# Decoder layer: latent attention, gated cross step, routed experts

A Trainium2 kernel in raw Bass, and a series of changes to it. Each change is traced through the code, then its result is given.

`plan` builds one list, `steps`, and the program of each engine but the sync engine walks it and runs its own branch for each step, so those engines share one order but meet only through semaphores. The sync engine loads the weights, the tensor engine fills PSUM banks handed out by `ring`, and the scalar and vector engines empty them, with `bank_filled` and `bank_emptied` counting both sides. Attention goes head by head: scores, an exponential on the scalar engine, `normalise` on the vector engine, transposes into `ps_pt`, a copy into `probsT`, then the product with `kv`. The next tiles' normalisation and latents, and the cross, gating and routing steps, are placed between heads. Large regions such as `reg_r` and `reg_t` are reused by several phases, and token rows are scattered to `expert_rows` by indirect DMA and gathered back after the experts.

## The inputs

The reference program's inputs, by name, type and shape:

~~~text
x: float32 [4, 256, 256]
fside_BxS2xS2_0: float32 [4, 256, 256]
ctx_1024: float32 [4, 256, 128]
L0_attn_w_kv_a: float32 [256, 320]
L0_attn_q_a_gamma: float32 [192]
L0_attn_w_qb: float32 [192, 3072]
L0_attn_kv_a_gamma: float32 [64]
L0_attn_w_kvb: float32 [64, 4096]
L0_attn_w_o: float32 [2048, 256]
L0_ffn_router_w: float32 [32, 256]
L0_ffn_e_bias: float32 [32]
L0_ffn_W_gate: float32 [32, 256, 128]
L0_ffn_W_up: float32 [32, 256, 128]
L0_ffn_W_down: float32 [32, 128, 256]
L0_ffn_shared_gate: float32 [256, 256]
L0_ffn_shared_up: float32 [256, 256]
L0_ffn_shared_down: float32 [256, 256]
~~~

## The kernel

This version passes the check below. Parts that the changes do not touch are left out, as marked.

~~~python
from contextlib import ExitStack
import concourse.bass as bass
from concourse import mybir
ALU = mybir.AluOpType
ACT = mybir.ActivationFunctionType
AX = mybir.AxisListType
F32 = mybir.dt.float32
BF16 = mybir.dt.bfloat16
U32 = mybir.dt.uint32
P = 128
B, S, D = 4, 256, 256
NT = B * S // P
NJ = S // P
KD = D // P
NH, DN, DR, DV, QL, KL = 16, 128, 64, 128, 192, 64
DQK = KL + DR
HC = 4
GH = 4
NHU = B * NH
E, TOPK, NG, TKG = 32, 4, 8, 3
EG = E // NG
CAP = 40
SLOTS = E * CAP
NS = SLOTS // P
XG = 4
NG_E = E // XG
XR = 64
I = 128
WE = 2 * KD * I + D
SM_SCALE = 1.0 / float(DN + DR) ** 0.5
EPS_LN, EPS_RMS, EPS_Q, QMAX = 1e-5, 1e-6, 1e-6, 127.0
ROUND = 12582912.0
NOSLOT = 4096.0
BANK_S, BANK_PT, BANK_O, BANK_Q, BANK_W = 0, 2, 3, 4, 5
NBANK = 8
NW = NBANK - BANK_W
C_ID, C_MASK, C_TRI, C_COS, C_SIN, C_I32, C_I8, C_SLOT0 = 0, 128, 256, 384, 512, 640, 672, 680
NCONST = 712
SLOTS_A, SLOTS_B, SLOTS_C = 9, 10, 5
NHOME = SLOTS_A + SLOTS_B + SLOTS_C
CROSS_AND_ROUTE = (
    ("x_stats", 0), ("x_norm", 2), ("x_T", 4), ("x_smooth", 2), ("x_scale", 1), ("x_back", 4), ("x_qscale", 1),
    ("x_round", 2), ("x_qT", 4), ("x_mm", 3), ("x_tanh", 1), ("x_gate", 1), ("x_smooth2", 2), ("x_scale2", 1),
    ("x_back2", 4), ("x_qscale2", 1), ("x_round2", 2), ("x_qT2", 4), ("x_mm2", 3), ("r_stats", 0), ("r_norm", 2),
    ("r_T", 4), ("r_logit", 3), ("r_groups", 1), ("r_best", 1), ("r_choose", 1), ("r_weights", 1), ("r_pos", 4),
    ("r_slots", 1)) + tuple((f"scatter{i}", 4) for i in range(NJ * TOPK))
def plan():
    places = [[] for _ in range(4 * NHU + 200)]
    steps = [("setup",), ("ln1_stats", 0), ("ln1_norm", 0), ("hT", 0), ("hT", 1), ("fused", 0), ("fused", 1),
             ("prepT", 0), ("latents", 0), ("prepT", 1), ("latents", 1), ("latT", 0), ("prepM", 0),
             ("prepT", 2), ("latT", 1), ("prepT", 3), ("prepT", 4), ("prepM", 1), ("prepT", 5), ("prepT", 6),
             ("prepM", 2), ("prepT", 7), ("ln1_stats", 1), ("ln1_norm", 1), ("prepM", 3)]
    for p, at in ((4, 0), (5, 3), (6, 9), (7, 13)):
        places[at].append(("prepT", 2 * p))
        places[at + 1].append(("prepT", 2 * p + 1))
        places[at + 3].append(("prepM", p))
    for b, at in ((1, 6), (2, 36), (3, 50)):
        if b > 1:
            places[at - 4].append(("ln1_stats", b))
            places[at - 2].append(("ln1_norm", b))
        for t in (2 * b, 2 * b + 1):
            for kind, gap in (("hT", 0), ("fused", 2), ("latents", 5), ("latT", 8)):
                places[at + gap].append((kind, t))
            at += 5
    units = [(NJ * b + j, c) for b in range(B) for c in range(NH // HC) for j in range(NJ)]
    ahead = 3
    for u in units[:ahead]:
        steps += [("q",) + u, ("rope",) + u, ("qT",) + u]
    for b in range(B):
        at = 4 * (NH * (b + 1) + 3) + 2 if b < B - 1 else 4 * NHU
        places[at].append(("y", 2 * b))
        places[at + 2].append(("y_add", 2 * b))
        places[at + 4].append(("y", 2 * b + 1))
        places[at + 5].append(("y_add", 2 * b + 1))
        at += 2
        at += 4
        for kind, gap in CROSS_AND_ROUTE:
            at += gap if b < B - 1 else min(gap, 2)
            places[at].append(("scatter", b, int(kind[-1])) if kind[:-1] == "scatter" else (kind, b))
        places[4 * (NH * b + (15 if b else 2)) + 3].append(("wx", b))
    places[4 * 5 + 1].append(("rwT",))
    for i in range(3):
        places[4 * (6 + i) + 1].append(("shT", i))
    steps += [("attention",)]
    for hn in range(NHU):
        steps.append(("scores", hn))
        steps += places[4 * hn]
# ... lines 88 to 122 left out
ITEMS = {
# ... lines 124 to 154 left out
def decoder_layer(nc, x, fside, ctx_w, w_kv_a, q_gamma, w_qb, kv_gamma, w_kvb, w_o, router_w, e_bias,
# ... lines 156 to 158 left out
    xp_dram = nc.dram_tensor("expert_rows", (SLOTS, D), F32, kind="Internal").ap()
    y_dram = nc.dram_tensor("expert_out", (E * XR, D), F32, kind="Internal").ap()
    with ExitStack() as stack:
        def sb(name, shape, dt=F32):
            return stack.enter_context(nc.sbuf_tensor(name, shape, dt))
        def sem(name):
            return stack.enter_context(nc.semaphore(name))
        psum = stack.enter_context(nc.psum_tensor("psum", [P, NBANK, 512], F32))
# ... lines 167 to 173 left out
        xres = sb("x_residual", [P, NT, D])
        neg_half = sb("neg_half", [P, 1])
        pos_half = sb("pos_half", [P, 1])
        gam_q = sb("gamma_q", [P, QL])
        gam_kv = sb("gamma_kv", [P, KL])
        bias_e = sb("e_bias", [P, E])
        w_mo = sb("w_folded_out", [P, NH // 2, D])
        fs = sb("fside", [P, B, 2, D])
        cx = sb("ctx", [P, B, 2, I])
        rwT = sb("router_wT", [P, KD, E])
        shT = sb("shared_wT", [P, 3, KD, D])
        reg_a = sb("region_a", [P, 6912])
        reg_b = sb("region_b", [P, 8192])
        reg_c = sb("region_c", [P, 4096])
        reg_g = sb("region_g", [P, 4096])
        reg_h = sb("region_h", [P, 4096])
        wq0 = reg_a[:, 0:NH * DN].rearrange("p (h m) -> p h m", h=NH)
        wkq = reg_a[:, 2048:6144].rearrange("p (h m) -> p h m", h=NH)
        wo = reg_b[:, 0:4096].rearrange("p (h d) -> p h d", h=NH)
        qT = reg_b[:, 4096:6144].rearrange("p (c h t) -> p c h t", c=2, h=HC)
        wf0 = reg_c[:, 0:2048].rearrange("p (h m) -> p h m", h=NH)
        wf1 = reg_c[0:64, 2048:4096].rearrange("p (h m) -> p h m", h=NH)
        oT = reg_g[:, :].rearrange("p (b i t) -> p b i t", b=2, i=NH // 2)
        xpT = reg_g[:, 0:KD * (SLOTS + XR - CAP)].rearrange("p (k s) -> p k s", k=KD)
        kv = reg_h[:, 0:1024].rearrange("p (t m) -> p t m", t=NT)
        kT = reg_h[:, 1024:2048].rearrange("p (b m) -> p b m", b=B)
        qn0 = reg_h[:, 2048:3072].rearrange("p (t m) -> p t m", t=NT)
# ... lines 201 to 203 left out
        def home(e):
            s = e % NHOME
            if s < SLOTS_A:
                r, o = reg_a, s * WE
            elif s < SLOTS_A + SLOTS_B:
                r, o = reg_b, (s - SLOTS_A) * WE
            else:
                r, o = reg_c, (s - SLOTS_A - SLOTS_B) * WE
            return r[:, o:o + WE]
        def gate_up_of(e):
            return home(e)[:, 0:2 * KD * I].rearrange("p (k m) -> p k m", k=KD)
        def down_of(e):
            return home(e)[:, 2 * KD * I:WE]
        reg_t = sb("region_t", [P, 3072])
        reg_r = sb("region_r", [P, 2048])
        wkva = reg_b[:, 6144:6784].rearrange("p (k n) -> p k n", k=KD)
        probs = reg_t[:, 0:1152].rearrange("p (u q) -> p u q", u=3)
        probsT = reg_t[:, 1152:2688].rearrange("p (u q) -> p u q", u=4)
        es = reg_t[:, 0:1024].rearrange("p (u q) -> p u q", u=2)
        act_s = reg_t[:, 1024:2048].rearrange("p (u k t) -> p u k t", u=2, k=2)
        th = reg_t[:, 2048:3072].rearrange("p (u q) -> p u q", u=4)
        hE = reg_r[:, 0:512].rearrange("p (u q) -> p u q", u=2)
        hET = reg_r[:, 512:1024].rearrange("p (u q) -> p u q", u=2)
        hn_f = reg_r[:, 0:512].rearrange("p (j d) -> p j d", j=NJ)
        hT_f = reg_r[:, 512:1024].rearrange("p (i m) -> p i m", i=2)
        wT = reg_g[:, 2048:3328].rearrange("p (i m) -> p i m", i=4)
        fused_s = reg_r[:, 1024:1344]
        sq = reg_r[:, 1408:1664]
        qn = reg_r[:, 1664:1664 + 2 * QL].rearrange("p (i m) -> p i m", i=2)
        qa = reg_r[:, 0:1024].rearrange("p (i d) -> p i d", i=4)
        gu = reg_r[:, 1024:2048].rearrange("p (i d) -> p i d", i=4)
        zeros = reg_g[:, 3584:4096]
        rw = reg_g[:, 3328:3584]
        ssq = sb("sum_squares", [P, NT, 2])
        rrms = sb("rrms", [P, NT, 2])
        weps = sb("rms_eps", [P, NT, 2])
        kr = sb("k_rope_tmp", [P, 2, DR])
        qs = sb("q_chunk", [P, 2, HC * DQK])
        qr = sb("q_rope_tmp", [P, 2, HC * DR])
        nmax = sb("neg_max", [P, NHU, 2])
        sums = sb("prob_sums", [P, NHU, NJ])
        rsum = sb("prob_rsums", [P, NHU, NJ])
        stats = sb("bn_stats", [P, 2, 6])
        mv = sb("mean_var", [P, 3, NT, 2])
# ... lines 248 to 253 left out
        wsT = sb("w_scaledT", [P, 512])
        rden = sb("rden", [P, B, 3])
        sm = sb("smooth", [P, B, 36])
        qb = sb("q_bf16", [P, 4, D], BF16)
        qTs = sb("qT_bf16", [P, 4, D], BF16)
        sbc = sb("scale_rows", [P, 2, D])
        h3 = sb("h_moe", [P, 2, NJ, D])
        h3T = sb("h_moeT", [P, B, KD, S])
        sc = sb("scores", [P, 3, NJ * E])
        reg_rt = sb("route", [P, 12 * NJ * E])
        rt = reg_rt[:, :].rearrange("p (i m) -> p i m", i=12)
        top = sb("top", [P, NJ, 8])
        topi = sb("top_index", [P, NJ, 8], U32)
        tif = sb("top_index_f32", [P, NJ, TOPK])
        oh = reg_t[:, 2688:2944]
        ohp = reg_rt[:, 3 * NJ * E:3 * NJ * E + 256]
        chosen = sb("chosen", [P, NT, E], BF16)
        slotf = sb("slot_f32", [P, 4, NJ * TOPK])
        scat = sb("slot_scatter", [P, NT, TOPK], U32)
        gath = sb("slot_gather", [P, NT, TOPK], U32)
        wtok = sb("token_weights", [P, NT, TOPK])
        h3T_flat = h3T[:].rearrange("p b k t -> p (b k t)")
        shw = h3T_flat[:, 0:1536].rearrange("p (i o d) -> p i o d", i=3, o=2)
        gbuf = reg_b[:, 0:2048].rearrange("p (n d) -> p n d", n=8)
        ld = {k: sem("ld_" + k) for k in ("consts", "x0", "x1", "x2", "x3", "wkva", "gam", "rope_cols", "fs", "cx", "rw", "sh", "bias")}
        ld_fold = [sem(f"ld_fold{i}") for i in range(2)]
        ld_experts = [sem(f"ld_experts{g}") for g in range(E // XG)]
# ... lines 281 to 294 left out
        block = stack.enter_context(nc.Block())
        def c_(o, n):
            return cst[:, o:o + n]
        ident = c_(C_ID, P)
        def bank(item):
            return psum[:, ring.at[item][0], :]
        def wait_empty(eng, item):
            k, before, _, _ = ring.at[item]
            if before:
                eng.wait_ge(bank_emptied[k], before)
        def wait_filled(eng, item):
            k, _, filled, _ = ring.at[item]
            eng.wait_ge(bank_filled[k], filled)
        def wait_emptied(eng, item):
            k, _, _, after = ring.at[item]
            eng.wait_ge(bank_emptied[k], after)
        def fills(ins, item):
            ins.then_inc(bank_filled[ring.at[item][0]], 1)
        def empties(ins, item):
            ins.then_inc(bank_emptied[ring.at[item][0]], 1)
        step_no = {}
        for step in steps:
            kind = "ln" if step[0] in ("ln1_stats", "x_stats", "r_stats") else step[0]
            step_no[step] = sum(1 for k in step_no.values() if k[0] == kind), kind
            step_no[step] = (kind, step_no[step][0])
        def nth(*step):
            return step_no[step][1]
        q_order = [step for step in steps if step[0] == "qT"]
        @block.sync
        def _(sp):
            def load_expert(e):
                s = ld_experts[e // XG]
                w = gate_up_of(e)
                sp.dma_start(w[:, :, 0:I], w_gate[e].rearrange("(k p) i -> p k i", p=P)).then_inc(s, 16)
                sp.dma_start(w[:, :, I:], w_up[e].rearrange("(k p) i -> p k i", p=P)).then_inc(s, 16)
                sp.dma_start(down_of(e), w_down[e]).then_inc(s, 16)
# ... lines 331 to 333 left out
            sp.dma_start(wkva[:], w_kv_a.rearrange("(k p) n -> p k n", p=P)).then_inc(ld["wkva"], 16)
            sp.dma_start(gam_q[:], q_gamma.partition_broadcast(P)).then_inc(ld["gam"], 16)
            sp.dma_start(gam_kv[:], kv_gamma.partition_broadcast(P)).then_inc(ld["gam"], 16)
            sp.dma_start(xres[:, 2:4, :], xt[1]).then_inc(ld["x1"], 16)
            wqh = w_qb.rearrange("p (h m) -> p h m", h=NH)
            kvh = w_kvb.rearrange("p (h m) -> p h m", h=NH)
            woh = w_o.rearrange("(h p) d -> p h d", p=P)
            for i in range(2):
                hs = slice(i * NH // 2, (i + 1) * NH // 2)
                sp.dma_start(wkq[0:KL, hs], kvh[:, hs]).then_inc(ld_fold[i], 16)
                sp.dma_start(wq0[:, hs], wqh[0:P, hs, 0:DN]).then_inc(ld_fold[i], 16)
                sp.dma_start(wkq[KL:P, hs, 0:DN], wqh[P:QL, hs, 0:DN]).then_inc(ld_fold[i], 16)
                sp.dma_start(wo[:, hs], woh[:, hs]).then_inc(ld_fold[i], 16)
            sp.dma_start(wf0[:, :, KL:], wqh[0:P, :, DN:]).then_inc(ld["rope_cols"], 16)
            sp.dma_start(wf1[:, :, KL:], wqh[P:QL, :, DN:]).then_inc(ld["rope_cols"], 16)
            sp.dma_start(xres[:, 4:6, :], xt[2]).then_inc(ld["x2"], 16)
            sp.dma_start(xres[:, 6:8, :], xt[3]).then_inc(ld["x3"], 16)
            sp.dma_start(fs[:], fside.rearrange("b (o p) d -> p b o d", p=P)).then_inc(ld["fs"], 16)
            sp.dma_start(cx[:], ctx_w.rearrange("b (o p) i -> p b o i", p=P)).then_inc(ld["cx"], 16)
            sp.dma_start(rw[0:E, :], router_w).then_inc(ld["rw"], 16)
            sp.dma_start(bias_e[:], e_bias.partition_broadcast(P)).then_inc(ld["bias"], 16)
            for i, w in enumerate((sh_gate, sh_up, sh_down)):
# ... lines 356 to 362 left out
            for e in range(SLOTS_A + 5):
                load_expert(e)
            wait_filled(sp, ("fused", NT - 1))
            for e in range(SLOTS_A + 8, SLOTS_A + SLOTS_B):
                load_expert(e)
            wait_filled(sp, q_order[-1])
            for e in range(SLOTS_A + SLOTS_B, NHOME):
                load_expert(e)
            sp.wait_ge(sg["scores_ready"], NHU)
            for e in range(SLOTS_A + 5, SLOTS_A + 8):
                load_expert(e)
            for b in range(B):
                sp.wait_ge(scattered[b], 16 * NJ * TOPK)
            for i in range(NS // 2):
                sp.dma_start(rows[:, 2 * i:2 * i + 2, :],
# ... lines 378 to 380 left out
            def store_outputs(i):
                wait_emptied(sp, ("dn", i))
                sp.dma_start(yv[:, 2 * i:2 * i + 2, :], ybuf[:, i % 3, :].rearrange("p (i d) -> p i d", i=2)
                             ).then_inc(y_stored[i], 16)
# ... lines 385 to 398 left out
        def _(pe):
            def mm(out_, lhsT, rhs, first=True, last=True):
                return nc.tensor.matmul(out_, lhsT, rhs, start=first, stop=last)
            def mm_halves(out_, lhsT, rhs, first=True, last=True):
                h = P // 2
                mm(out_[0:h], lhsT[:, 0:h], rhs, first, last)
                return mm(out_[h:P], lhsT[:, h:P], rhs, first, last)
            def turn(out_, in_, idn=None):
                return nc.tensor.transpose(out_, in_, ident if idn is None else idn)
            def bf(item):
                return bank(item).bitcast(BF16)
            for step in steps:
# ... lines 411 to 413 left out
                elif kind == "hT":
                    t, = a
                    pe.wait_ge(sg["h_ready"], nth("ln1_stats", t // NJ) + 1)
                    wait_empty(pe, step)
                    for k in range(KD):
# ... lines 419 to 430 left out
                elif kind == "latT":
                    t, = a
                    pe.wait_ge(sg["lat_ready"], t + 1)
                    wait_empty(pe, step)
                    turn(bank(step)[:, 0:P], qn[:, t % 2, 0:P])
                    turn(bank(step)[:, P:2 * P], kv[:, t, :])
                    fills(turn(bank(step)[0:64, 2 * P:3 * P], qn[:, t % 2, P:QL]), step)
                elif kind == "prepT":
                    h, = a
                    if h % (NH // 2) == 0:
                        pe.wait_ge(ld_fold[h // (NH // 2)], 16 * 4)
                    wait_empty(pe, step)
                    turn(bank(step)[:, 0:P], wq0[:, h, :])
# ... lines 444 to 480 left out
                elif kind == "scores":
# ... lines 482 to 496 left out
                    mm(o[:, P:3 * P], q[:, P:2 * P], kT[:, b, :], True, False)
                    mm(o[:, 2 * P:3 * P], id_bf[:], mask_bf[:], False, True).then_inc(sg["scores_ready"], 1)
                elif kind == "probsT":
                    hn, = a
                    pe.wait_ge(sg["probs_normed"], hn + 1)
                    if hn >= 1:
                        pe.wait_ge(sg["probsT_copied"], hn)
                    for i in range(3):
                        last = turn(ps_pt[:, i * P:(i + 1) * P], probs[:, hn % 3, i * P:(i + 1) * P])
                    last.then_inc(sg["probsT_done"], 1)
                elif kind == "pv":
                    pr, = a
                    b = pr // (NH // 2)
                    pe.wait_ge(sg["probsT_copied"], 2 * pr + 2)
                    if pr % 2 == 0 and pr:
                        pe.wait_ge(sg["heads_copied"], pr // 2)
# ... lines 513 to 516 left out
                    for i in range(2):
                        last = mm(ps_o[i * KL:(i + 1) * KL, c0 + P:c0 + S], kv[:, 2 * b + 1, 0:KL],
                                  probsT[:, (2 * pr + i) % 4, 2 * P:3 * P], False, True)
                    last.then_inc(sg["heads_done"], 1)
                elif kind == "tail":
                    pe.wait_ge(sg["exp_done"], NHU)
                    pe.wait_ge(sg["probsT_copied"], NHU)
                    pe.wait_ge(sg["heads_copied"], NHU // GH)
                elif kind == "y":
                    t, = a
                    pe.wait_ge(sg["heads_copied"], (NH // GH) * (t // NJ + 1))
                    wait_empty(pe, step)
                    for i in range(NH // 2):
# ... lines 530 to 548 left out
                elif kind == "rwT":
                    pe.wait_ge(ld["rw"], 16)
                    wait_empty(pe, step)
                    for k in range(KD):
# ... lines 553 to 564 left out
                elif kind == "x_T":
                    b, = a
                    item = ("xT", b)
                    pe.wait_ge(sg["h_ready"], nth("x_stats", b) + 1)
                    wait_empty(pe, item)
                    for k in range(KD):
# ... lines 571 to 649 left out
                elif kind == "r_T":
                    b, = a
                    item = ("h3T", b)
                    pe.wait_ge(sg["h_ready"], nth("r_stats", b) + 1)
                    wait_empty(pe, item)
                    for k in range(KD):
# ... lines 656 to 751 left out
        def _(act):
            def copy(out_, in_, scale=1.0):
                return nc.scalar.activation(out_, in_, ACT.Copy, scale=scale)
            for step in steps:
                kind, a = step[0], step[1:]
                if kind == "hT":
                    t, = a
                    wait_filled(act, step)
                    if t >= 2:
                        wait_filled(act, ("fused", t - 2))
                    empties(copy(hT_f[:, t % 2, :], bank(step)[:, 0:256]), step)
                elif kind == "fused":
                    t, = a
                    wait_filled(act, step)
                    if t >= 1:
                        act.wait_ge(sg["squares_ready"], t)
                        act.wait_ge(sg["lat_ready"], t)
                    nc.scalar.activation(sq[:, 0:QL], bank(step)[:, 0:QL], ACT.Square, scale=float(QL) ** -0.5,
                                         accum_out=ssq[:, t, 0:1])
                    nc.scalar.activation(sq[:, QL:QL + KL], bank(step)[:, QL:QL + KL], ACT.Square,
                                         scale=float(KL) ** -0.5, accum_out=ssq[:, t, 1:2]
                                         ).then_inc(sg["squares_ready"], 1)
                    empties(copy(fused_s, bank(step)[:, 0:QL + KL + DR]), step)
                elif kind == "latT":
                    t, = a
                    wait_filled(act, step)
                    copy(qn0[:, t, :], bank(step)[:, 0:P])
                    copy(kT[:, t // 2, (t % 2) * P:(t % 2 + 1) * P], bank(step)[:, P:2 * P])
                    empties(copy(qn1[:, t, :], bank(step)[0:64, 2 * P:3 * P]), step)
                elif kind == "prepT" and a[0] % 2 == 0:
                    h, = a
                    wait_filled(act, step)
                    if h >= 4:
                        wait_filled(act, ("prepM", h // 2 - 2))
                    empties(copy(wT[:, h % 4, :], bank(step)[:, 0:320]), step)
                elif kind == "q":
                    t, c = a
                    u = nth(*step)
                    wait_filled(act, step)
                    if u >= 2:
# ... lines 792 to 795 left out
                elif kind == "qT":
# ... lines 797 to 799 left out
                    C = (NH // HC) * b + c
                    if C >= 2:
                        act.wait_ge(sg["scores_ready"], HC * (C - 1))
                    empties(copy(qT[:, C % 2, :, (t % 2) * P:(t % 2 + 1) * P],
                                 bank(step).rearrange("p (h m) -> p h m", h=HC)), step)
                elif kind == "scores":
                    hn, = a
                    act.wait_ge(sg["max_ready"], hn + 1)
                    if hn >= 3:
                        act.wait_ge(sg["probsT_done"], hn - 2)
                    s = psum[:, BANK_S + hn % 2, :]
                    nc.scalar.activation(probs[:, hn % 3, 0:P], s[:, 0:P], ACT.Exp, bias=nmax[:, hn, 0:1],
                                         accum_out=sums[:, hn, 0:1])
                    nc.scalar.activation(probs[:, hn % 3, P:3 * P], s[:, P:3 * P], ACT.Exp, bias=nmax[:, hn, 1:2],
                                         accum_out=sums[:, hn, 1:2]).then_inc(sg["exp_done"], 1)
                elif kind == "pv" and a[0] % 2 == 1:
                    pr, = a
                    b, i0 = pr // (NH // 2), (pr % (NH // 2)) - 1
                    act.wait_ge(sg["heads_done"], pr + 1)
                    if b >= 2 and i0 == 0:
                        for j in range(NJ):
                            wait_filled(act, ("y", NJ * (b - 2) + j))
                    if b == 1 and i0 == 0:
                        act.wait_ge(sg["xp_zeroed"], 16 * (NS // 2))
                    copy(oT[:, b % 2, i0:i0 + 2, :].rearrange("p i t -> p (i t)"), ps_o
                         ).then_inc(sg["heads_copied"], 1)
                elif kind == "wx":
# ... lines 827 to 874 left out
                elif kind == "x_scale2":
                    b, = a
                    act.wait_ge(sg["smooth_ready2"], b + 1)
                    wait_filled(act, ("xs", b))
                    copy(xsT[:, 0:256], gu[:, 3, :], sm[:, b, 22:23]).then_inc(sg["scaledT_a"], 1)
                elif kind == "x_qscale2":
                    b, = a
# ... lines 882 to 941 left out
        def _(dve):
            v = nc.vector
            chain = [0]
            def link(ins):
                chain[0] += 1
                ins.then_inc(sg["dve_chain"], 1)
                dve.wait_ge(sg["dve_chain"], chain[0])
            def normalise(hn):
                dve.wait_ge(sg["exp_done"], hn + 1)
                link(v.reciprocal(rsum[:, hn, :], sums[:, hn, :]))
                pr = probs[:, hn % 3, :]
                v.tensor_scalar(pr[:, 0:P], pr[:, 0:P], rsum[:, hn, 0:1], None, ALU.mult)
                v.tensor_scalar(pr[:, P:3 * P], pr[:, P:3 * P], rsum[:, hn, 1:2], None, ALU.mult
                                ).then_inc(sg["probs_normed"], 1)
            def ln_stats(tag, b):
                for j in range(NJ):
                    link(v.bn_stats(stats[:, j, :], xres[:, NJ * b + j, :]))
                for j in range(NJ):
                    last = v.bn_aggr(mv[:, tag, NJ * b + j, :], stats[:, j, :])
                last.then_inc(sg["ln_stats"], 1)
            def ln_normalise(tag, b, i, dst):
                dve.wait_ge(sg["ln_rstd"], i + 1)
                for j in range(NJ):
                    t = NJ * b + j
                    last = v.tensor_scalar(dst(j), xres[:, t, :], mv[:, tag, t, 0:1], rstd[:, tag, t:t + 1],
                                           ALU.subtract, ALU.mult)
                last.then_inc(sg["h_ready"], 1)
            for step in steps:
                kind, a = step[0], step[1:]
                if kind == "setup":
                    v.memset(zeros, 0.0).then_inc(sg["zeros_ready"], 1)
                    link(v.memset(ones_bf[:], 1.0))
                elif kind == "ln1_stats":
                    b, = a
                    dve.wait_ge(ld[f"x{b}"], 16)
                    ln_stats(0, b)
                elif kind == "ln1_norm":
                    b, = a
                    if b >= 1:
                        for j in range(NJ):
                            wait_filled(dve, ("hT", NJ * (b - 1) + j))
                    ln_normalise(0, b, nth("ln1_stats", b), lambda j: hn_f[:, j, :])
                    if b == 0:
                        dve.wait_ge(ld["consts"], 16)
                        v.tensor_copy(id_bf[:], ident)
                        v.tensor_copy(mask_bf[:], c_(C_MASK, P))
                        v.tensor_copy(tri_bf[:], c_(C_TRI, P)).then_inc(sg["consts_ready"], 1)
                elif kind == "latents":
                    t, = a
                    if t == 0:
                        dve.wait_ge(ld["gam"], 32)
                    dve.wait_ge(sg["rms_ready"], t + 1)
                    wait_emptied(dve, ("fused", t))
                    if t >= 2:
                        wait_filled(dve, ("latT", t - 2))
                    v.scalar_tensor_tensor(qn[:, t % 2, :], fused_s[:, 0:QL], rrms[:, t, 0:1], gam_q[:],
                                           ALU.mult, ALU.mult)
                    v.scalar_tensor_tensor(kv[:, t, 0:KL], fused_s[:, QL:QL + KL], rrms[:, t, 1:2], gam_kv[:],
                                           ALU.mult, ALU.mult)
                    if t >= 1:
                        dve.wait_ge(sg["lat_ready"], t)
                    kp = fused_s[:, QL + KL:QL + KL + DR]
                    o = (t % NJ) * DR
                    v.tensor_tensor(kr[:, 0, :], kp, c_(C_COS + o, DR), ALU.mult)
                    link(v.tensor_tensor(kr[:, 1, :].rearrange("p (two x) -> p two x", two=2)[:, ::-1, :],
                                         kp.rearrange("p (two x) -> p two x", two=2),
                                         c_(C_SIN + o, DR).rearrange("p (two x) -> p two x", two=2), ALU.mult))
                    v.tensor_tensor(kv[:, t, KL:], kr[:, 0, :], kr[:, 1, :], ALU.add).then_inc(sg["lat_ready"], 1)
                elif kind == "prepT" and a[0] % 2 == 1:
                    h, = a
                    wait_filled(dve, step)
                    if h >= 4:
                        wait_filled(dve, ("prepM", h // 2 - 2))
                    empties(v.tensor_copy(wT[:, h % 4, :], bank(step)[:, 0:320]), step)
                elif kind == "prepM":
                    p, = a
                    wait_filled(dve, step)
                    pb = bank(step)
                    v.tensor_copy(wf0[:, 2 * p:2 * p + 2, 0:KL], pb[:, 0:128].rearrange("p (h m) -> p h m", h=2))
                    v.tensor_copy(wf1[:, 2 * p:2 * p + 2, 0:KL],
                                  pb[0:64, 128:256].rearrange("p (h m) -> p h m", h=2))
                    empties(v.tensor_copy(w_mo[:, p, :], pb[:, 256:512]), step)
                elif kind == "rope":
                    t, c = a
# ... lines 1026 to 1036 left out
                    v.tensor_tensor(qp, qp,
                                    c_(C_COS + o, DR).rearrange("p (o x) -> p o x", o=1).broadcast_to([P, HC, DR]),
                                    ALU.mult).then_inc(sg["rope_parts"], 1)
                elif kind == "scores":
# ... lines 1041 to 1043 left out
                    dve.wait_ge(sg["scores_ready"], hn + 1)
                    s = psum[:, BANK_S + hn % 2, :]
                    v.tensor_reduce(nmax[:, hn, 0:1], s[:, 0:P], AX.X, ALU.max, negate=True)
                    v.tensor_reduce(nmax[:, hn, 1:2], s[:, P:3 * P], AX.X, ALU.max, negate=True
                                    ).then_inc(sg["max_ready"], 1)
                elif kind == "probsT":
                    hn, = a
                    if hn == NHU - 2:
                        normalise(NHU - 1)
                    dve.wait_ge(sg["probsT_done"], hn + 1)
                    if hn >= 4:
                        dve.wait_ge(sg["heads_done"], hn // 2 - 1)
                    v.tensor_copy(probsT[:, hn % 4, :], ps_pt[:, 0:384]).then_inc(sg["probsT_copied"], 1)
                elif kind == "y_add":
                    t, = a
                    item = ("y", t)
                    wait_filled(dve, item)
                    empties(v.tensor_tensor(xres[:, t, :], bank(item)[:, 0:D], xres[:, t, :], ALU.add), item)
                    if t == NT - 1:
                        v.memset(xpT[:, :, SLOTS:], 0.0).then_inc(sg["padding_ready"], 1)
                elif kind == "wx":
                    b, = a
# ... lines 1066 to 1069 left out
                    link(v.tensor_reduce(rden[:, b, 2:3], cxT[:], AX.X, ALU.max, apply_absolute_value=True))
                    link(v.tensor_scalar(rden[:, b, :], rden[:, b, :], EPS_Q, None, ALU.max))
                    link(v.reciprocal(rden[:, b, :], rden[:, b, :]))
                elif kind == "x_stats":
# ... lines 1074 to 1176 left out
                elif kind == "r_norm":
                    b, = a
                    if b >= 2:
                        dve.wait_ge(scattered[b - 2], 16 * NJ * TOPK)
                        wait_filled(dve, ("h3T", b - 2))
                    ln_normalise(2, b, nth("r_stats", b), lambda j: h3[:, b % 2, j, :])
# ... lines 1183 to 1337 left out
        def _(pool):
            g = nc.gpsimd
            chain = [0]
            def link(ins):
                chain[0] += 1
                ins.then_inc(sg["pool_chain"], 1)
                pool.wait_ge(sg["pool_chain"], chain[0])
            for step in steps:
# ... lines 1346 to 1350 left out
                elif kind in ("ln1_stats", "x_stats", "r_stats"):
                    b, = a
                    tag = ("ln1_stats", "x_stats", "r_stats").index(kind)
                    tt = slice(NJ * b, NJ * (b + 1))
                    pool.wait_ge(sg["ln_stats"], nth(*step) + 1)
                    link(g.tensor_scalar(vtmp[:, tag, tt], mv[:, tag, tt, 1], EPS_LN, None, ALU.add))
                    g.tensor_tensor(rstd[:, tag, tt], vtmp[:, tag, tt], neg_half[:].broadcast_to([P, NJ]), ALU.pow
# ... lines 1358 to 1370 left out
                elif kind == "x_T":
                    b, = a
                    pool.wait_ge(sg["ratio_ready"], b + 1)
                    g.tensor_tensor(sm[:, b, 4:6], sm[:, b, 2:4], pos_half[:].broadcast_to([P, 2]), ALU.pow
                                    ).then_inc(sg["smooth_root"], 1)
                elif kind == "x_gate":
                    b, = a
                    pool.wait_ge(sg["ratio2_ready"], b + 1)
                    g.tensor_tensor(sm[:, b, 20:21], sm[:, b, 19:20], pos_half[:], ALU.pow
                                    ).then_inc(sg["smooth_root2"], 1)
                elif kind == "scatter":
                    b, i = a
                    if i == 0:
                        pool.wait_ge(sg["slots_ready"], b + 1)
                        if b == 0:
                            pool.wait_ge(sg["xp_zeroed"], 16 * (NS // 2))
                    j, k = i // TOPK, i % TOPK
                    g.indirect_dma_start(
                        out=xp_dram, out_offset=bass.IndirectOffsetOnAxis(ap=scat[:, NJ * b + j, k:k + 1], axis=0),
                        in_=h3[:, b % 2, j, :], in_offset=None, bounds_check=SLOTS - 1, oob_is_err=False
                    ).then_inc(scattered[b], 16)
                elif kind == "combine":
                    t, = a
                    if t == 0:
                        for i in range(NG_E):
                            pool.wait_ge(y_stored[i], 16)
                    if t >= 2:
                        pool.wait_ge(sg["combined"], t - 1)
                    for k in range(TOPK):
                        n = (t % 2) * TOPK + k
                        g.indirect_dma_start(
                            out=gbuf[:, n, :], out_offset=None, in_=y_dram,
                            in_offset=bass.IndirectOffsetOnAxis(ap=gath[:, t, k:k + 1], axis=0),
                            bounds_check=E * XR - 1, oob_is_err=False).then_inc(gathered[n], 16)
def shape_constants():
    import numpy as np
# ... lines 1407 to 1422 left out
_INS = ['x', 'fside_BxS2xS2_0', 'ctx_1024', 'L0_attn_w_kv_a', 'L0_attn_q_a_gamma', 'L0_attn_w_qb',
        'L0_attn_kv_a_gamma', 'L0_attn_w_kvb', 'L0_attn_w_o', 'L0_ffn_router_w', 'L0_ffn_e_bias', 'L0_ffn_W_gate',
        'L0_ffn_W_up', 'L0_ffn_W_down', 'L0_ffn_shared_gate', 'L0_ffn_shared_up', 'L0_ffn_shared_down']
def kernel(**inputs):
# ... lines 1427 to 1434 left out
    for name, a in given.items():
        arrays[f"in_{name}_dram"] = a
        args.append(nc.dram_tensor(f"in_{name}_dram", a.shape, _mybir.dt.from_np(a.dtype), kind="ExternalInput").ap())
    args.append(nc.dram_tensor("out_0_dram", (B, S, D), F32, kind="ExternalOutput").ap())
# ... lines 1439 to 1442 left out
~~~

## The check

Each version is built for the chip and then run in the instruction-level simulator with its race detector on. The run must end, and the outputs must be finite and agree with the reference within bounds. A version can fail by a data race (a PSUM bank conflict among them), a semaphore race, a deadlock, NaN or inf, wrong values, a read of memory that it has not written, or a refusal by the build. The simulator fills memory that was never written with NaN and refuses most reads of bytes that still belong to an earlier tile.

## Change 1, to the kernel above

This one passes the check and is taken as given; some later changes start from it.

~~~diff
--- before.py
+++ after.py
@@ -39,11 +39,11 @@
 SLOTS_A, SLOTS_B, SLOTS_C = 9, 10, 5
 NHOME = SLOTS_A + SLOTS_B + SLOTS_C
 CROSS_AND_ROUTE = (
-    ("x_stats", 0), ("x_norm", 2), ("x_T", 4), ("x_smooth", 2), ("x_scale", 1), ("x_back", 4), ("x_qscale", 1),
-    ("x_round", 2), ("x_qT", 4), ("x_mm", 3), ("x_tanh", 1), ("x_gate", 1), ("x_smooth2", 2), ("x_scale2", 1),
-    ("x_back2", 4), ("x_qscale2", 1), ("x_round2", 2), ("x_qT2", 4), ("x_mm2", 3), ("r_stats", 0), ("r_norm", 2),
-    ("r_T", 4), ("r_logit", 3), ("r_groups", 1), ("r_best", 1), ("r_choose", 1), ("r_weights", 1), ("r_pos", 4),
-    ("r_slots", 1)) + tuple((f"scatter{i}", 4) for i in range(NJ * TOPK))
+    ("x_stats", 0), ("x_norm", 2), ("x_T", 2), ("x_smooth", 3), ("x_scale", 1), ("x_back", 2), ("x_qscale", 3), ("x_round", 2),
+    ("x_qT", 2), ("x_mm", 3), ("x_tanh", 2), ("x_gate", 2), ("x_smooth2", 3), ("x_scale2", 1), ("x_back2", 2), ("x_qscale2", 2),
+    ("x_round2", 2), ("x_qT2", 2), ("x_mm2", 2), ("r_stats", 2), ("r_norm", 3), ("r_T", 2), ("r_logit", 2),
+    ("r_groups", 2), ("r_best", 1), ("r_choose", 2), ("r_weights", 2), ("r_pos", 1), ("r_slots", 1),
+    ("scatter0", 2), ("scatter1", 2), ("scatter2", 2), ("scatter3", 2))
 def plan():
     places = [[] for _ in range(4 * NHU + 200)]
     steps = [("setup",), ("ln1_stats", 0), ("ln1_norm", 0), ("hT", 0), ("hT", 1), ("fused", 0), ("fused", 1),
@@ -67,7 +67,7 @@
     for u in units[:ahead]:
         steps += [("q",) + u, ("rope",) + u, ("qT",) + u]
     for b in range(B):
-        at = 4 * (NH * (b + 1) + 3) + 2 if b < B - 1 else 4 * NHU
+        at = 4 * (NH * (b + 1) + 3) if b < B - 1 else 4 * NHU
         places[at].append(("y", 2 * b))
         places[at + 2].append(("y_add", 2 * b))
         places[at + 4].append(("y", 2 * b + 1))
@@ -180,6 +180,7 @@
         w_mo = sb("w_folded_out", [P, NH // 2, D])
         fs = sb("fside", [P, B, 2, D])
         cx = sb("ctx", [P, B, 2, I])
+        rw = sb("router_w", [P, D])
         rwT = sb("router_wT", [P, KD, E])
         shT = sb("shared_wT", [P, 3, KD, D])
         reg_a = sb("region_a", [P, 6912])
@@ -233,7 +234,6 @@
         qa = reg_r[:, 0:1024].rearrange("p (i d) -> p i d", i=4)
         gu = reg_r[:, 1024:2048].rearrange("p (i d) -> p i d", i=4)
         zeros = reg_g[:, 3584:4096]
-        rw = reg_g[:, 3328:3584]
         ssq = sb("sum_squares", [P, NT, 2])
         rrms = sb("rrms", [P, NT, 2])
         weps = sb("rms_eps", [P, NT, 2])
@@ -260,13 +260,12 @@
         h3 = sb("h_moe", [P, 2, NJ, D])
         h3T = sb("h_moeT", [P, B, KD, S])
         sc = sb("scores", [P, 3, NJ * E])
-        reg_rt = sb("route", [P, 12 * NJ * E])
-        rt = reg_rt[:, :].rearrange("p (i m) -> p i m", i=12)
+        rt = reg_r[:, 0:12 * NJ * E].rearrange("p (i m) -> p i m", i=12)
         top = sb("top", [P, NJ, 8])
         topi = sb("top_index", [P, NJ, 8], U32)
         tif = sb("top_index_f32", [P, NJ, TOPK])
-        oh = reg_t[:, 2688:2944]
-        ohp = reg_rt[:, 3 * NJ * E:3 * NJ * E + 256]
+        oh = reg_r[:, 768:1024]
+        ohp = reg_r[:, 1024:1280]
         chosen = sb("chosen", [P, NT, E], BF16)
         slotf = sb("slot_f32", [P, 4, NJ * TOPK])
         scat = sb("slot_scatter", [P, NT, TOPK], U32)
@@ -975,18 +974,16 @@
                     b, = a
                     dve.wait_ge(ld[f"x{b}"], 16)
                     ln_stats(0, b)
-                elif kind == "ln1_norm":
-                    b, = a
                     if b >= 1:
                         for j in range(NJ):
                             wait_filled(dve, ("hT", NJ * (b - 1) + j))
-                    ln_normalise(0, b, nth("ln1_stats", b), lambda j: hn_f[:, j, :])
+                    ln_normalise(0, b, nth(*step), lambda j: hn_f[:, j, :])
                     if b == 0:
                         dve.wait_ge(ld["consts"], 16)
                         v.tensor_copy(id_bf[:], ident)
                         v.tensor_copy(mask_bf[:], c_(C_MASK, P))
                         v.tensor_copy(tri_bf[:], c_(C_TRI, P)).then_inc(sg["consts_ready"], 1)
-                elif kind == "latents":
+                elif kind == "fused":
                     t, = a
                     if t == 0:
                         dve.wait_ge(ld["gam"], 32)
@@ -1384,11 +1381,12 @@
                         pool.wait_ge(sg["slots_ready"], b + 1)
                         if b == 0:
                             pool.wait_ge(sg["xp_zeroed"], 16 * (NS // 2))
-                    j, k = i // TOPK, i % TOPK
-                    g.indirect_dma_start(
-                        out=xp_dram, out_offset=bass.IndirectOffsetOnAxis(ap=scat[:, NJ * b + j, k:k + 1], axis=0),
-                        in_=h3[:, b % 2, j, :], in_offset=None, bounds_check=SLOTS - 1, oob_is_err=False
-                    ).then_inc(scattered[b], 16)
+                    for m in range(2):
+                        j, k = (2 * i + m) // TOPK, (2 * i + m) % TOPK
+                        g.indirect_dma_start(
+                            out=xp_dram, out_offset=bass.IndirectOffsetOnAxis(ap=scat[:, NJ * b + j, k:k + 1], axis=0),
+                            in_=h3[:, b % 2, j, :], in_offset=None, bounds_check=SLOTS - 1, oob_is_err=False
+                        ).then_inc(scattered[b], 16)
                 elif kind == "combine":
                     t, = a
                     if t == 0:
~~~

## Change 2, on top of change 1

~~~diff
--- before.py
+++ after.py
@@ -228,7 +228,6 @@
         hn_f = reg_r[:, 0:512].rearrange("p (j d) -> p j d", j=NJ)
         hT_f = reg_r[:, 512:1024].rearrange("p (i m) -> p i m", i=2)
         wT = reg_g[:, 2048:3328].rearrange("p (i m) -> p i m", i=4)
-        fused_s = reg_r[:, 1024:1344]
         sq = reg_r[:, 1408:1664]
         qn = reg_r[:, 1664:1664 + 2 * QL].rearrange("p (i m) -> p i m", i=2)
         qa = reg_r[:, 0:1024].rearrange("p (i d) -> p i d", i=4)
@@ -764,13 +763,11 @@
                     wait_filled(act, step)
                     if t >= 1:
                         act.wait_ge(sg["squares_ready"], t)
-                        act.wait_ge(sg["lat_ready"], t)
                     nc.scalar.activation(sq[:, 0:QL], bank(step)[:, 0:QL], ACT.Square, scale=float(QL) ** -0.5,
                                          accum_out=ssq[:, t, 0:1])
                     nc.scalar.activation(sq[:, QL:QL + KL], bank(step)[:, QL:QL + KL], ACT.Square,
                                          scale=float(KL) ** -0.5, accum_out=ssq[:, t, 1:2]
                                          ).then_inc(sg["squares_ready"], 1)
-                    empties(copy(fused_s, bank(step)[:, 0:QL + KL + DR]), step)
                 elif kind == "latT":
                     t, = a
                     wait_filled(act, step)
@@ -974,35 +971,37 @@
                     b, = a
                     dve.wait_ge(ld[f"x{b}"], 16)
                     ln_stats(0, b)
+                elif kind == "ln1_norm":
+                    b, = a
                     if b >= 1:
                         for j in range(NJ):
                             wait_filled(dve, ("hT", NJ * (b - 1) + j))
-                    ln_normalise(0, b, nth(*step), lambda j: hn_f[:, j, :])
+                    ln_normalise(0, b, nth("ln1_stats", b), lambda j: hn_f[:, j, :])
                     if b == 0:
                         dve.wait_ge(ld["consts"], 16)
                         v.tensor_copy(id_bf[:], ident)
                         v.tensor_copy(mask_bf[:], c_(C_MASK, P))
                         v.tensor_copy(tri_bf[:], c_(C_TRI, P)).then_inc(sg["consts_ready"], 1)
-                elif kind == "fused":
+                elif kind == "latents":
                     t, = a
                     if t == 0:
                         dve.wait_ge(ld["gam"], 32)
                     dve.wait_ge(sg["rms_ready"], t + 1)
-                    wait_emptied(dve, ("fused", t))
                     if t >= 2:
                         wait_filled(dve, ("latT", t - 2))
-                    v.scalar_tensor_tensor(qn[:, t % 2, :], fused_s[:, 0:QL], rrms[:, t, 0:1], gam_q[:],
+                    item = ("fused", t)
+                    pb = bank(item)
+                    v.scalar_tensor_tensor(qn[:, t % 2, :], pb[:, 0:QL], rrms[:, t, 0:1], gam_q[:], ALU.mult, ALU.mult)
+                    v.scalar_tensor_tensor(kv[:, t, 0:KL], pb[:, QL:QL + KL], rrms[:, t, 1:2], gam_kv[:],
                                            ALU.mult, ALU.mult)
-                    v.scalar_tensor_tensor(kv[:, t, 0:KL], fused_s[:, QL:QL + KL], rrms[:, t, 1:2], gam_kv[:],
-                                           ALU.mult, ALU.mult)
-                    if t >= 1:
-                        dve.wait_ge(sg["lat_ready"], t)
-                    kp = fused_s[:, QL + KL:QL + KL + DR]
+                    kp = pb[:, QL + KL:QL + KL + DR]
                     o = (t % NJ) * DR
                     v.tensor_tensor(kr[:, 0, :], kp, c_(C_COS + o, DR), ALU.mult)
-                    link(v.tensor_tensor(kr[:, 1, :].rearrange("p (two x) -> p two x", two=2)[:, ::-1, :],
-                                         kp.rearrange("p (two x) -> p two x", two=2),
-                                         c_(C_SIN + o, DR).rearrange("p (two x) -> p two x", two=2), ALU.mult))
+                    empties(v.tensor_tensor(kr[:, 1, :].rearrange("p (two x) -> p two x", two=2)[:, ::-1, :],
+                                            kp.rearrange("p (two x) -> p two x", two=2),
+                                            c_(C_SIN + o, DR).rearrange("p (two x) -> p two x", two=2), ALU.mult),
+                            item)
+                    wait_emptied(dve, item)
                     v.tensor_tensor(kv[:, t, KL:], kr[:, 0, :], kr[:, 1, :], ALU.add).then_inc(sg["lat_ready"], 1)
                 elif kind == "prepT" and a[0] % 2 == 1:
                     h, = a
~~~

The change drops `fused_s`, lets the vector engine read the `fused` PSUM bank directly and empty it at `latents`, and restores `ln1_norm` and `latents` as its steps. Two things are to be checked: whether the tensor engine can supply all that the vector engine awaits before `latents` while that bank stays unemptied, and whether `kr` is rewritten only after the previous tile's add has read it.

Between the fill of `("fused", 0)` and `("latents", 0)` the vector engine needs nothing more from the tensor engine, since its `prepT` branch takes only odd heads. `("latents", 0)` itself empties tile 0's bank. Before `("latents", 1)` it awaits `("prepT", 1)`, the second bank item after `("fused", 1)`. A ring of at least three banks lets that fill go ahead without the unemptied bank, and the banks from `BANK_W` on alone number 3, as `NW` says.

`kr` has a single copy that every tile rewrites. `wait_emptied(dve, item)` covers the two products into `kr`, but the add that reads them is issued after it and raises only `lat_ready`. The diff deletes the vector engine's `dve.wait_ge(sg["lat_ready"], t)`, and the scalar engine's squares no longer await `lat_ready` either. At tile 1 the waits left are the `prepT` fill and `rms_ready` at 2.

So tile 1's product into `kr[:, 0, :]` is unordered against tile 0's add. On a chip three vector instructions stand between, in a queue that the Trainium skill's "PSUM — Partial Sum Buffer" calls strict FIFO, but no wait orders the two, and the race detector asks for one.

Verdict: it fails with a data race.

Result: the version failed with a data race.

~~~text
RaceCondition: Single-core race (core 0)
WRITE(k_rope_tmp) without proper synchronization with prior op READ(k_rope_tmp) which is DVE instruction #16, but this WRITE is only synchronized with DVE instructions through #15.
Prior Instruction I-3422 : DVE TensorTensor wait:S[bank_emptied2]>=1 out=[dt.float32@region_h_set+64:[[4096, 128], [1, 64]]] in=[dt.float32@k_rope_tmp_set:[[128, 128], [1, 64]], dt.float32@k_rope_tmp_set+64:[[128, 128], [1, 64]]] op=AluOpType.add  update:S[lat_ready]++1
Current Instruction I-3428 : DVE TensorTensor out=[dt.float32@k_rope_tmp_set:[[128, 128], [1, 64]]] in=[dt.float32@psum_set+1792:[[4096, 128], [1, 64]], dt.float32@consts_set+448:[[712, 128], [1, 64]]] op=AluOpType.mult 
~~~

## Change 3, on top of change 1

~~~diff
--- before.py
+++ after.py
@@ -764,7 +764,6 @@
                     wait_filled(act, step)
                     if t >= 1:
                         act.wait_ge(sg["squares_ready"], t)
-                        act.wait_ge(sg["lat_ready"], t)
                     nc.scalar.activation(sq[:, 0:QL], bank(step)[:, 0:QL], ACT.Square, scale=float(QL) ** -0.5,
                                          accum_out=ssq[:, t, 0:1])
                     nc.scalar.activation(sq[:, QL:QL + KL], bank(step)[:, QL:QL + KL], ACT.Square,
@@ -974,16 +973,18 @@
                     b, = a
                     dve.wait_ge(ld[f"x{b}"], 16)
                     ln_stats(0, b)
+                elif kind == "ln1_norm":
+                    b, = a
                     if b >= 1:
                         for j in range(NJ):
                             wait_filled(dve, ("hT", NJ * (b - 1) + j))
-                    ln_normalise(0, b, nth(*step), lambda j: hn_f[:, j, :])
+                    ln_normalise(0, b, nth("ln1_stats", b), lambda j: hn_f[:, j, :])
                     if b == 0:
                         dve.wait_ge(ld["consts"], 16)
                         v.tensor_copy(id_bf[:], ident)
                         v.tensor_copy(mask_bf[:], c_(C_MASK, P))
                         v.tensor_copy(tri_bf[:], c_(C_TRI, P)).then_inc(sg["consts_ready"], 1)
-                elif kind == "fused":
+                elif kind == "latents":
                     t, = a
                     if t == 0:
                         dve.wait_ge(ld["gam"], 32)
~~~

The change returns the vector engine's normalisation and latent work to the `ln1_norm` and `latents` steps, and removes the scalar engine's wait on `lat_ready` at `fused`. Two things are to be checked: whether `ln_normalise` raises `h_ready` in the order that the `nth` counts assume, and whether the copy into `fused_s` for one tile follows every read of the previous tile's `fused_s`.

`nth("ln1_stats", b)` numbers all statistics steps in list order, and each `ln_normalise` raises `h_ready` once. The opening steps hold the pairs for blocks 0 and 1. `places` puts block 2's pair at 32 and 34, block 3's at 46 and 48, and the first `x_stats` at 82. Each `ln1_norm` comes before the next statistics step, so this order holds.

`fused_s` is one buffer, `reg_r[:, 1024:1344]`, and the list runs `("fused", 0), ("fused", 1), ("prepT", 0), ("latents", 0)`. At `("fused", 1)` the scalar engine now awaits its own bank's fill and `squares_ready` at 1. That increment sits on tile 0's second Square, issued before tile 0's `copy(fused_s, ...)`, and the copy raises only `bank_emptied`.

The deleted wait covered both hazards, because the vector engine raises `lat_ready` after `wait_emptied(dve, ("fused", 0))` and after its reads. Tile 1's copy now writes the same 320 columns unordered against tile 0's copy, the first conflict met. It is equally unordered against the reads at `("latents", 0)`, so tile 0's values can be overwritten unread.

Verdict: it fails with a data race.

Result: the version failed with a data race.

~~~text
RaceCondition: Single-core race (core 0)
WRITE(region_r) without proper synchronization with prior op WRITE(region_r) which is Activation instruction #5, but this WRITE is only synchronized with Activation instructions through #4.
Prior Instruction I-2535 : ACT Activation out=[dt.float32@region_r_set+1024:[[2048, 128], [1, 320]]] in=[dt.float32@psum_set+1024:[[4096, 128], [1, 320]], 0, 1, 0] func=ActivationFunctionType.Copy  update:S[bank_emptied2]++1
Current Instruction I-2540 : ACT Activation out=[dt.float32@region_r_set+1024:[[2048, 128], [1, 320]]] in=[dt.float32@psum_set+1536:[[4096, 128], [1, 320]], 0, 1, 0] func=ActivationFunctionType.Copy  update:S[bank_emptied3]++1
~~~

## Change 4, to the kernel above

~~~diff
--- before.py
+++ after.py
@@ -33,6 +33,7 @@
 NOSLOT = 4096.0
 BANK_S, BANK_PT, BANK_O, BANK_Q, BANK_W = 0, 2, 3, 4, 5
 NBANK = 8
+PT_DVE = 0
 NW = NBANK - BANK_W
 C_ID, C_MASK, C_TRI, C_COS, C_SIN, C_I32, C_I8, C_SLOT0 = 0, 128, 256, 384, 512, 640, 672, 680
 NCONST = 712
@@ -812,6 +813,12 @@
                                          accum_out=sums[:, hn, 0:1])
                     nc.scalar.activation(probs[:, hn % 3, P:3 * P], s[:, P:3 * P], ACT.Exp, bias=nmax[:, hn, 1:2],
                                          accum_out=sums[:, hn, 1:2]).then_inc(sg["exp_done"], 1)
+                elif kind == "probsT" and a[0] % 2 != PT_DVE:
+                    hn, = a
+                    act.wait_ge(sg["probsT_done"], hn + 1)
+                    if hn >= 4:
+                        act.wait_ge(sg["heads_done"], hn // 2 - 1)
+                    copy(probsT[:, hn % 4, :], ps_pt[:, 0:384]).then_inc(sg["probsT_copied"], 1)
                 elif kind == "pv" and a[0] % 2 == 1:
                     pr, = a
                     b, i0 = pr // (NH // 2), (pr % (NH // 2)) - 1
@@ -1050,10 +1057,11 @@
                     hn, = a
                     if hn == NHU - 2:
                         normalise(NHU - 1)
-                    dve.wait_ge(sg["probsT_done"], hn + 1)
-                    if hn >= 4:
-                        dve.wait_ge(sg["heads_done"], hn // 2 - 1)
-                    v.tensor_copy(probsT[:, hn % 4, :], ps_pt[:, 0:384]).then_inc(sg["probsT_copied"], 1)
+                    if hn % 2 == PT_DVE:
+                        dve.wait_ge(sg["probsT_done"], hn + 1)
+                        if hn >= 4:
+                            dve.wait_ge(sg["heads_done"], hn // 2 - 1)
+                        v.tensor_copy(probsT[:, hn % 4, :], ps_pt[:, 0:384]).then_inc(sg["probsT_copied"], 1)
                 elif kind == "y_add":
                     t, = a
                     item = ("y", t)
~~~

The change adds `PT_DVE` and splits the copies of `ps_pt` into `probsT`, leaving even heads on the vector engine and giving odd heads to the scalar engine. Two things are to be checked: whether `probsT_copied`, now raised by two engines, still counts heads in order, and whether the scalar engine's wait on `probsT_done` never depends on work that it issues later.

Both copy branches wait for `probsT_done` at `hn + 1`, and the tensor engine starts head `hn`'s transposes only once `probsT_copied` is `hn`. The copy of head `hn + 1` therefore cannot begin before the copy of head `hn` has raised its count. The engines alternate, and a count of `hn + 1` means heads 0 to `hn`. `pv` at `2 * pr + 2` has both its heads, and `ps_pt` has one user at a time. An odd head's `heads_done` value, `hn // 2 - 1`, equals that of the even head before it, already passed.

`probsT_done` at `hn + 1` needs `normalise(hn)`, which needs `exp_done` from the scalar engine's `("scores", hn)`. In the kernel as it stood the vector engine awaited this chain at `("probsT", hn)`, and the chain passes through `max_ready`, which it raises itself at `("scores", hn)`. That step so stands earlier in `steps`, which the diff leaves alone, and the scalar engine has issued both Exps before it waits. The preceding even copy is the vector engine's, and `normalise(NHU - 1)` stays outside the new `if`. In the printed branches, whatever the tensor and vector engines await from the scalar engine ahead of that step belongs to earlier steps, so holding the scalar engine there closes no circle.

Verdict: it passes the check.

Result: the version passed the check.

## Change 5, on top of change 1

~~~diff
--- before.py
+++ after.py
@@ -974,16 +974,18 @@
                     b, = a
                     dve.wait_ge(ld[f"x{b}"], 16)
                     ln_stats(0, b)
+                elif kind == "ln1_norm":
+                    b, = a
                     if b >= 1:
                         for j in range(NJ):
                             wait_filled(dve, ("hT", NJ * (b - 1) + j))
-                    ln_normalise(0, b, nth(*step), lambda j: hn_f[:, j, :])
+                    ln_normalise(0, b, nth("ln1_stats", b), lambda j: hn_f[:, j, :])
                     if b == 0:
                         dve.wait_ge(ld["consts"], 16)
                         v.tensor_copy(id_bf[:], ident)
                         v.tensor_copy(mask_bf[:], c_(C_MASK, P))
                         v.tensor_copy(tri_bf[:], c_(C_TRI, P)).then_inc(sg["consts_ready"], 1)
-                elif kind == "fused":
+                elif kind == "latents":
                     t, = a
                     if t == 0:
                         dve.wait_ge(ld["gam"], 32)
~~~

The change moves the vector engine's normalisation from `ln1_stats` back to `ln1_norm`, and its latent work from `fused` back to `latents`, with all waits kept. Two things are to be checked: whether the vector engine can reach `latents` for one tile while the scalar engine waits on `lat_ready` at the next tile's `fused`, and whether `h_ready` still rises in the order given by `nth`.

The list runs `("fused", 0)`, `("fused", 1)`, `("prepT", 0)`, `("latents", 0)`. At `("fused", 1)` the scalar engine stops for `lat_ready` at 1. The vector engine has no `fused` branch and takes only odd `prepT` heads, so its next work is `("latents", 0)`. There it needs `ld["gam"]` at 32, `rms_ready` at 1, and the copy that the scalar engine issued at `("fused", 0)`. The version it starts from awaited the same `rms_ready` count with the scalar engine held at the same wait, so that count needs nothing later.

The add then raises `lat_ready` and frees the scalar engine. For later tiles `latents` of the tile before stands ahead of `fused`: 11 before 13, 41 before 43, 55 before 57. The kept waits still order each copy into `fused_s` after the previous reads.

`h_ready` rises once per `ln_normalise`. Blocks 0 and 1 have their pairs in the opening steps, block 2 at 32 and 34, block 3 at 46 and 48, all ahead of the first `x_stats` at 82. No statistics step falls inside a pair, so the rises follow `nth`.

Verdict: it passes the check.

Result: the version passed the check.
